# A change to a kernel

A Trainium2 kernel in raw Bass. Each change is traced through the code before it is run; then its result is given, and at the end why.

## The inputs

From the reference program:

~~~python
kernel_name = 'mk_metaformer_d1_conv_nhwc256_391ef7'
~~~

The reference program's inputs, by name, type and shape:

~~~text
x: float32 [4, 64, 64, 256]
L0_ffn_W_gat: float32 [256, 16]
L0_ffn_att_src: float32 [4, 4]
L0_ffn_att_dst: float32 [4, 4]
L0_ffn_b_gat: float32 [16]
L0_ffn_ln_gamma: float32 [16]
L0_ffn_ln_beta: float32 [16]
L0_ffn_W1: float32 [4, 256, 512]
L0_ffn_b1: float32 [4, 512]
L0_ffn_W2: float32 [4, 512, 256]
L0_ffn_b2: float32 [4, 256]
L0_ffn_edge_index: int32 [2, 1048576]
~~~

## The kernel

This version passes the check below. Parts that the changes do not touch are left out, as marked.

~~~python
import numpy as np
import concourse.bass as bass
from concourse import mybir
F32 = mybir.dt.float32
BF16 = mybir.dt.bfloat16
I32 = mybir.dt.int32
ALU = mybir.AluOpType
ACT = mybir.ActivationFunctionType
AX = mybir.AxisListType
P = 128
IMAGES, SIDE, D = 4, 64, 256
M = SIDE * SIDE
TOKENS = IMAGES * M
TILES = TOKENS // P
PAIRS = TILES // 2
PAIRS_OF_IMAGE = M // P // 2
DC = D // P
BANK = 512
CORR_CHUNKS = M // BANK
EXPERTS, HEADS, HID = 4, 4, 512
HC = HID // P
GAT = HEADS * EXPERTS
TAB = HEADS + GAT + HEADS
# ... lines 24 to 27 left out
EQ = 4
# ... lines 29 to 34 left out
MASKED = -1.0e30
SUPER = P
GROUPS = SUPER // 4
SCAT = 128
SCAT_SEMS = 8
SUM_SLOTS = 4
# ... lines 41 to 61 stand in the diff
          ((0, 1), (2, 4), (3, 8), (5, 6), (7, 12), (9, 10), (11, 13), (14, 15)),
          ((1, 3), (2, 5), (4, 8), (6, 9), (7, 11), (10, 13), (12, 14)),
          ((1, 2), (3, 5), (4, 11), (6, 8), (7, 9), (10, 12), (13, 14)),
          ((2, 3), (4, 5), (6, 7), (8, 9), (10, 11), (12, 13)),
# ... lines 66 to 114 left out
    for how, layer, block in plan:
# ... lines 116 to 138 left out
        before = layer
    return out, before, inside
LAYERS = [[(side + a, side + z) for side in (0, WIRES) for a, z in layer] for layer in layers()]
UP_TO_32 = len(LAYERS) - 7
SORT_PLAN = ([("corr", LAYERS[0], by_64)] + [("tile", x, by_64) for x in LAYERS[1:UP_TO_32]]
             + [("swapped", LAYERS[UP_TO_32], by_bit0)] + [("tile", x, by_bit0) for x in LAYERS[UP_TO_32 + 1:-2]])
LAST_PLAN = [("tile", LAYERS[-2], by_bit0), ("swapped", LAYERS[-1], no_block)]
MERGE_PLAN = ([("full", LAYERS[-2], by_bit3), ("tile", LAYERS[-1], by_bit3),
# ... lines 147 to 156 left out
NET_COLS = NET_AT[-1]
def ticks_of_round(plan, first):
    wires = len(SORT_PLAN)
# ... lines 160 to 173 stand in the diff
    r = np.arange(P)
    c[:, C_IDENT:C_IDENT + P] = np.eye(P)
    c[:, C_RANK:C_RANK + P] = (r[:, None] < r[None, :]) + BIG * np.eye(P)
    c[:, C_ONES:C_ONES + P] = 1.0
# ... lines 178 to 199 left out
STAGES = sort_stages()
N_STAGES = len(STAGES)
SPARSE = 4
N_FULL = N_STAGES - SPARSE
MERGES = sorted({p for p, _ in STAGES})
N_CARRIED = 2 * len(MERGES)
FIRST_MERGE = sum(p == WIRES for p, _ in STAGES)
# ... lines 207 to 212 left out
def first_of(p):
    return STAGES.index((p, p))
def edges_of(buf, p, which):
    w, at, apart = ((p // 4, 1, 5), (p // 8, 0, 15))[which]
    return buf.rearrange("p (n m w) -> p n m w", m=2 * p // w, w=w)[:, :, at::apart, :]
# ... lines 218 to 223 left out
    at = set(positions)
# ... lines 225 to 238 left out
        first = min(lo - n * apart for n, (_, lo, _) in enumerate(runs))
# ... lines 240 to 250 left out
        for step in range(1, STEP):
# ... lines 252 to 277 left out
TOP = 1 << (SPARSE - 1)
assert all(RANKS.index(q) == q // STEP for q in RANKS) and KEPT[1] == {M - 1} and KEPT[2] <= KEPT[TOP]
BROUGHT = {8: sorted(KEPT[8]), 4: sorted(KEPT[4] - KEPT[2]), 2: []}
class Tally:
    def __init__(self, engine, sem, base=0):
        self.engine, self.sem, self.base, self.n = engine, sem, base, 0
# ... lines 284 to 286 left out
    def wait(self):
        self.engine.wait_ge(self.sem, self.base + self.n)
# ... lines 289 to 293 left out
def build(nc, x, w_gat, att_src, att_dst, b_gat, ln_gamma, ln_beta, w1, b1, w2, b2, edges, consts, out):
    sb = nc.alloc_sbuf_tensor
    sem = nc.alloc_semaphore
    def scratch(name, shape, dt=F32):
        return nc.dram_tensor(name, shape, dt, kind="Internal").ap()
    settled = [sem(f"settled_{e}") for e in ("vector", "gpsimd", "sync", "tensor", "scalar")]
    xnt_d = scratch("xnt_d", [P, DC, TOKENS])
    hk_d = scratch("hk_d", [P, DC, TOKENS])
# ... lines 302 to 312 left out
    arena = sb("arena", [P, 10 * M], F32)
    xnt = arena[:, 6 * M:8 * M].rearrange("p (c m) -> p c m", c=DC)
    w1s = arena[:, 8 * M:9 * M].rearrange("p (e c f) -> p e c f", e=EXPERTS, c=DC)
    w2s = arena[:, 9 * M:10 * M].rearrange("p (e m f) -> p e m f", e=EXPERTS, m=HC)
# ... lines 317 to 323 stand in the diff
    ones_bf = sb("ones_bf", [P, P], BF16)
    iota_bf = sb("iota_bf", [P, 2, P], BF16)
    many = sb("many", [P, TILES], F32)
    last_row = sb("last_row", [P, TAB], F32)
# ... lines 328 to 330 left out
    psum = nc.alloc_psum_tensor("psum", [P, 8, BANK], F32)
# ... lines 332 to 334 left out
    def carve(first, shape, dt=F32):
# ... lines 336 to 346 left out
    b.arena, b.att_dst, b.att_src, b.b1, b.b1s, b.b2 = (
        arena, att_dst, att_src, b1, b1s, b2)
    b.b2s, b.b_gat, b.carve, b.chunk_tile_d, b.consts, b.counts = (
        b2s, b_gat, carve, chunk_tile_d, consts, counts)
    b.cst, b.edges, b.eps, b.gat, b.gathered_d, b.ident = (
        cst, edges, eps, gat, gathered_d, ident)
    b.iota, b.iota_bf, b.ln_beta, b.ln_gamma, b.loops_d, b.ones = (
        iota, iota_bf, ln_beta, ln_gamma, loops_d, ones)
    b.ones_bf, b.order_bf, b.out_t, b.place_d, b.psum, b.rank_bf = (
        ones_bf, order_bf, out_t, place_d, psum, rank_bf)
    b.sb, b.sem, b.settled, b.sorted_d, b.table_d, b.w1 = (
        sb, sem, settled, sorted_d, table_d, w1)
    b.w1s, b.w2, b.w2s, b.w_gat, b.words_d, b.wtab = (
        w1s, w2, w2s, w_gat, words_d, wtab)
    b.x2_d, b.x_t, b.xnt, b.xnt_d, b.y_d = (
        x2_d, x_t, xnt, xnt_d, y_d)
    b.hk_d, b.net, b.many, b.last_row = hk_d, net, many, last_row
# ... lines 364 to 370 left out
def prepare(nc, b):
    sem, carve, psum = b.sem, b.carve, b.psum
    const_in, weight_in = sem("const_in"), sem("weight_in")
# ... lines 374 to 381 left out
    stats_ready, std_ready, normed, turned, turned_copied = (
        sem("stats_ready"), sem("std_ready"), sem("normed"), sem("turned"), sem("turned_copied"))
# ... lines 384 to 386 left out
    at = 0
# ... lines 388 to 414 left out
    N_E = ECOLS // ECHUNK // 2
    SUBS = ECHUNK // 64
    N_X = TILES // 8
# ... lines 418 to 424 stand in the diff
                sp.dma_start(b.gat[:, n, :], v.rearrange("(o k) -> o k", o=1).broadcast_to([P, GAT])).then_inc(
                    const_in, 16)
            sp.dma_start(b.wtab[:, :, HEADS:HEADS + GAT], b.w_gat.rearrange("(c p) n -> p c n", p=P)).then_inc(
                const_in, 16)
# ... lines 429 to 434 left out
            for e in range(EXPERTS):
                with nc.allow_non_contiguous_dma("biases by hidden unit"):
                    sp.dma_start(b.b1s[:, e, :], b.b1[e].rearrange("(m p) -> p m", p=P)).then_inc(weight_in, 16)
            sp.dma_start(b.b2s[:], b.b2[:, :]).then_inc(weight_in, 16)
            for s in range(2):
                sp.dma_start(xs[s], x_q[s]).then_inc(x_in[s], 16)
            with sp.Fori(0, N_X) as i:
                for s in range(2):
# ... lines 443 to 445 left out
                    sp.dma_start(b.hk_d[:, :, bass.ds(tok, 512)], ht[s]).then_inc(xt_out[s], 16)
                    nxt = ((i * 2 + s + 2) % (TILES // 4))
                    sp.dma_start(xs[s], x_q[bass.ds(nxt, 1)].rearrange("o p q d -> (o p) q d")).then_inc(x_in[s], 16)
            sp.wait_ge(fill_out, 64)
            sp.wait_ge(weight_in, 16 * (EXPERTS + 1))
# ... lines 451 to 580 left out
def rank(nc, b):
    sem, carve, psum = b.sem, b.carve, b.psum
    RING = 4 * RING_GROUPS
    PAIR_OF_HOTS = 2 * SUPER * P
    flat = b.arena[:].bitcast(BF16)
# ... lines 586 to 588 left out
    at = PAIR_OF_HOTS // 2 + RING * P
# ... lines 590 to 607 left out
    carry = carve(at + 2760, [2, P])
# ... lines 609 to 618 left out
    before = carve(0, [CHUNK_COLS, P])
# ... lines 620 to 632 left out
        here, there = slot * SUPER * P + j * P, PAIR_OF_HOTS + (j - 1) % RING * P
        return flat[:, here:here + 2 * (there - here)].rearrange("p (two c) -> p two c", two=2)[:, :, 0:P]
    with nc.Block() as block:
# ... lines 636 to 786 left out
        def _(act):
# ... lines 788 to 802 left out
            with act.Fori(0, SUPERS // 2) as i:
                for s in range(2):
# ... lines 805 to 807 left out
                    nc.scalar.activation(count_bf, psum[:, 4, 0:P], ACT.Copy).then_inc(count_copied, 1)
                    act.wait_ge(carry_sum_ready, k + 1)
                    nc.scalar.activation(carry[0:1, 1 - s, :], psum[0:1, 7, 0:P], ACT.Copy).then_inc(carry_ready, 1)
                    steps_of(k + 1, 1 - s)
        @block.sync
        def _(sp):
# ... lines 814 to 824 left out
def pool_rows(nc, b):
    sem, carve, psum, sb = b.sem, b.carve, b.psum, b.sb
    keys = [b.arena[:, 2 * n * M:2 * (n + 1) * M] for n in range(2)]
    fresh = b.arena[:, 4 * M:6 * M]
    fresh_low = fresh[:, 2 * (M - LO):].rearrange("p (g m) -> p g m", g=2)
# ... lines 830 to 836 stand in the diff
    tt = sb("tt", [P, DC, 2 * P], F32)
    tab = sb("tab", [P, 2, TAB], F32)
    hid = sb("hid", [P, HC, 2 * P], F32)
    ys = sb("ys", [P, 2, D], F32)
# ... lines 841 to 848 left out
    hk_in, rows_in, weight_in = sem("hk_in"), sem("rows_in"), sem("ffn_weight_in")
    fe_ready = [sem(f"fe_ready{s}") for s in range(SLOTS)]
    fe_copied = [sem(f"fe_copied{s}") for s in range(SLOTS)]
    sorted_, carried = sem("sorted"), sem("carried")
    tailed = sem("tailed")
    resid_in, x2_ready, x2_out = sem("resid_in"), sem("x2_ready"), sem("x2_out")
    std_ready, tn_ready, tn_turned, tt_ready = sem("std2_ready"), sem("tn_ready"), sem("tn_turned"), sem("tt_ready")
    tab_ready, tab_copied, tab_out = sem("tab_ready"), sem("tab_copied"), sem("tab_out")
    hid_ready, gelu_ready, y_ready, y_copied = sem("hid_ready"), sem("gelu_ready"), sem("y_ready"), sem("y_copied")
    y_out = sem("y_out")
# ... lines 859 to 861 left out
    x_p = b.x_t.rearrange("(i g) p d -> i p g d", g=2)
    x2_p = b.x2_d.rearrange("(i g) p d -> i p g d", g=2)
    y_p = b.y_d.rearrange("(i g) p (e d) -> i p e g d", g=2, e=EXPERTS)
# ... lines 865 to 996 stand in the diff
            def down(i, e, n):
# ... lines 998 to 1005 stand in the diff
                if first:
# ... lines 1007 to 1048 stand in the diff
                dve.wait_ge(tailed, (i + 1) * SPARSE)
                dve.wait_ge(resid_in, (i + 1) * 16)
                t = Tally(dve, dve_step, base=i * STEPS)
                t.then(nc.vector.tensor_tensor(x2[:], x2[:], pooled[:], ALU.add))
# ... lines 1053 to 1061 left out
            def normalise(i):
# ... lines 1063 to 1068 left out
                last.then_inc(tn_ready, 1)
# ... lines 1070 to 1083 left out
            def sparse(i, s, k, after_first):
                source, target = both[(s - 1) % 2], both[s % 2]
                if s == N_FULL:
                    dve.wait_ge(sorted_, (i + 1) * 2 * N_FULL)
                    dve.wait_ge(carried, (i + 1) * N_CARRIED)
                else:
                    dve.wait_ge(tailed, i * SPARSE + (s - N_FULL))
                if k == 1 and after_first:
                    dve.wait_ge(tn_turned, i)
                for ops, other, op in zip(RANK_OPS if k == 1 else SPARSE_OPS[k], (k, -k), (ALU.max, ALU.min)):
                    for runs in ops:
                        to = pooled[:, :, runs[2]:runs[2] + runs[5]] if k == 1 else covered(target, runs, 0, True)
                        last = nc.vector.tensor_tensor(to, covered(source, runs, 0, k < TOP),
                                                       covered(source, runs, other, k < TOP), op)
                for q in [M - 1] if k == 1 else BROUGHT[k]:
                    at, to = place(q) if k < TOP else q, place(q)
# ... lines 1100 to 1102 left out
            def compare(source, target, p, k):
                hi_in, lo_in = compared(source, p, k)
                hi_out, lo_out = compared(target, p, k)
                nc.vector.tensor_tensor(hi_out, hi_in, lo_in, ALU.max)
                return nc.vector.tensor_tensor(lo_out, hi_in, lo_in, ALU.min)
# ... lines 1108 to 1111 left out
            def bring_together(source, target, g):
                for n in range(0, M // 1024, 2):
                    hi_in, lo_in = block_of(source, n, g), block_of(source, n + 1, g)
                    at = g * M + n * 1024
# ... lines 1116 to 1122 stand in the diff
                        sparse(i, s, k, after_first)
                        continue
                    source, target = keys[(s - 1) % 2], keys[s % 2]
                    whole = edge if s < FIRST_MERGE else 2 * M
# ... lines 1127 to 1134 stand in the diff
                            across = (p, k) in ((1024, 1024), (1024, 512)) or s == FIRST_MERGE
                            dve.wait_ge(sorted_, (i * N_FULL + s) * 2 + (0 if across else h - 1))
                            if h == 0 and k in (p // 4, p // 16):
# ... lines 1138 to 1191 stand in the diff
            def turn(i):
# ... lines 1193 to 1272 stand in the diff
                        pool.wait_ge(scattered[k], i * (2 * per_sem * 16) + (s * per_sem * 16 if s else 0))
                    pool.sem_inc(b.settled[1], 1)
                    col = (i * 2 + s) * SCAT
# ... lines 1276 to 1292 left out
def segment_max(nc, b):
    sem, carve, psum = b.sem, b.carve, b.psum
    N = SUM_SLOTS
    R = range(N)
    MOST = (MAX_CHUNKS + N) // N
    table = carve(0, [TILES, TAB])
    top = carve(TILES * TAB, [TILES, HEADS])
    at = TILES * (TAB + HEADS)
# ... lines 1301 to 1304 left out
    source = [carve(at + 16 * s + 4, [EQ], I32) for s in R]
# ... lines 1306 to 1323 left out
    spread_ready, turned = of_slots("spread_ready"), of_slots("turned")
# ... lines 1325 to 1431 left out
    sem, carve, psum = b.sem, b.carve, b.psum
    W = HEADS + GAT
    table = carve(0, [TILES, TAB])
    top = carve(TILES * TAB, [TILES, HEADS])
    at = TILES * (TAB + HEADS)
# ... lines 1437 to 1462 left out
    info_step, low_ready, hot_ready, turned, copied, looked_up, z_step, exp_ready, value_ready, summed, added = (
        sem_("info_step"), sem_("low_ready"), sem_("hot_ready"), sem_("turned"), sem_("copied"), sem_("looked_up"),
        sem_("z_step"), sem_("exp_ready"), sem_("value_ready"), sem_("summed"), sem_("added"))
# ... lines 1466 to 1592 left out
    sem, carve, psum = b.sem, b.carve, b.psum
    W = HEADS + GAT
    table = carve(0, [TILES, TAB])
    at = TILES * (TAB + HEADS)
# ... lines 1597 to 1610 left out
    place = carve(at + 6784, [TILES, EXPERTS])
# ... lines 1612 to 1614 left out
    step, own_ready, own_exp, var_ready, std_ready, less_ready, gate_exp = (
        sem("route_step"), sem("own_ready"), sem("own_exp"), sem("route_var_ready"), sem("route_std_ready"),
        sem("less_ready"), sem("gate_exp"))
# ... lines 1618 to 1679 left out
    Q, SLOTS = 2, 3
# ... lines 1681 to 1688 left out
    ROUNDS = TILES // Q
# ... lines 1690 to 1757 left out
~~~

## The check

Each version is built for the chip and then run in the instruction-level simulator with its race detector on. The run must end, and the outputs must be finite and agree with the reference within bounds. A version can fail by a data race, a semaphore race, a deadlock, NaN or inf, wrong values, a read of memory that it has not written, or a refusal by the build. The simulator fills memory that was never written with NaN and refuses most reads of bytes that still belong to an earlier tile. The race detector takes semaphore waits and drains, with what follows from them, as order. Queue order serves between TensorE's matmuls and transposes, except in the row-tile case below; on another engine it does not order a compute instruction's write after an earlier compute instruction's read, whatever the distance. It also counts as data races, when nothing orders them, two engines on one PSUM bank and 32-partition quadrant, reads included; two matmuls from different row tiles of one tiling mode into one bank and quadrant; and two Pool instructions in which different Q7 cores both read or both write the same 16 partitions, the cores being counted from each operand's start partition. A wait on an engine's compute instruction covers its earlier compute instructions. Most reads of SBUF or PSUM bytes last written under another tensor's name are refused, padding included.

## Change 1, to the kernel above

~~~diff
--- before.py
+++ after.py
@@ -41,21 +41,23 @@
 RING_GROUPS, LAG = 4, 2
 HI_AT = 7 * M + M // 2
 LOW_AT = HI_AT + (ECOLS + SUPER) // 2
-C_IDENT, C_RANK, C_ONES, C_IOTA = 0, P, 2 * P, 3 * P
-C_DIAG = 5 * P
+C_IDENT, C_IOTA = 0, P
+C_LIFT = C_IOTA + 2 * P
+C_MEET = C_LIFT + 1
+C_KEPT = C_MEET + 1
+C_RANK, C_ONES = C_KEPT, C_KEPT + P
+C_DIAG = C_ONES + P
 C_FOLD = C_DIAG + 64
 C_CID = C_FOLD + 16
 C_WINDOW = C_CID + CHUNK_COLS
 C_BEFORE = C_WINDOW + 2 * P - 1
 C_PICK = C_BEFORE + 3 * GROUPS
-C_LIFT = C_PICK + GROUPS
-C_MEET = C_LIFT + 1
-C_ALL = C_MEET + 1
+C_ALL = C_PICK + GROUPS
 C_NET = C_ALL
 WIRES = P
 HALF = WIRES // 2
 UNIT_GROUPS = 4
-SLOTS = 2
+SLOTS = 3
 SORT16 = (((0, 5), (1, 4), (2, 12), (3, 13), (6, 7), (8, 9), (10, 15), (11, 14)),
           ((0, 2), (1, 10), (3, 6), (4, 7), (5, 14), (8, 11), (9, 12), (13, 15)),
           ((0, 8), (1, 3), (2, 11), (4, 13), (5, 9), (6, 10), (7, 15), (12, 14)),
@@ -160,14 +162,49 @@
     at = [NET_AT[n] for n in list(range(wires)) + list(range(first, first + len(plan)))]
     out = [(how, a, layer == halving(2 * WIRES, WIRES)) for (how, layer, _), a in zip(SORT_PLAN + plan, at)]
     return out + [("wires", NET_AT[wires], False)]
-MERGED_ROUNDS = 1
-LO = MERGED_ROUNDS * SLOTS * UNIT_GROUPS * WIRES
-ROUNDS = M // WIRES // UNIT_GROUPS // SLOTS
-FRONT = [ticks_of_round(MERGE_PLAN, len(SORT_PLAN) + 1 + len(LAST_PLAN)) if j < MERGED_ROUNDS else
-         ticks_of_round(LAST_PLAN, len(SORT_PLAN) + 1) for j in range(ROUNDS)]
-TICK_OF = [(j, t) for j in range(ROUNDS) for t in range(len(FRONT[j]))]
-PER_PAIR = len(TICK_OF)
-LAST_FIRST = PER_PAIR - len(FRONT[-1]) + 1
+UNITS = M // WIRES // UNIT_GROUPS
+UNIT_KEYS = UNIT_GROUPS * WIRES
+MERGED_UNITS = 4
+PLAIN_UNITS = UNITS - MERGED_UNITS
+LO = MERGED_UNITS * UNIT_KEYS
+BODY_PAIRS = SLOTS
+PLAIN_TICKS = ticks_of_round(LAST_PLAN, len(SORT_PLAN) + 1)
+MERGED_TICKS = ticks_of_round(MERGE_PLAN, len(SORT_PLAN) + 1 + len(LAST_PLAN))
+BEHIND = 10
+class Stream:
+    def __init__(self, slot):
+        self.entries, self.after_corr, self.after_pair, self.first_wires = [], [], [], []
+        for r in range(BODY_PAIRS):
+            corr = None
+            for u in range(UNITS):
+                if (r * UNITS + u) % SLOTS == slot:
+                    ticks = PLAIN_TICKS if u < PLAIN_UNITS else MERGED_TICKS
+                    corr = len(self.entries) + 1
+                    self.entries += [(r, u, t) for t in range(len(ticks))]
+            self.after_corr.append(corr)
+            self.after_pair.append(len(self.entries))
+def ticks_of_unit(u):
+    return PLAIN_TICKS if u < PLAIN_UNITS else MERGED_TICKS
+STREAMS = [Stream(s) for s in range(SLOTS)]
+BODY = len(STREAMS[0].entries)
+assert all(len(x.entries) == BODY for x in STREAMS)
+def half_tick(h):
+    x, s = divmod(h, SLOTS)
+    n = x - s * BEHIND
+    return s, -(n // BODY), n % BODY
+def found(r, u, t):
+    for h in range(SLOTS * (BODY + SLOTS * BEHIND)):
+        s, n = h % SLOTS, h // SLOTS - h % SLOTS * BEHIND
+        if n >= 0 and STREAMS[s].entries[n % BODY] == (r, u, t):
+            return h
+FIRST_WIRES = [found(r, 0, len(PLAIN_TICKS) - 1) for r in range(BODY_PAIRS)]
+LAST_WIRES = [max(found(r, u, len(ticks_of_unit(u)) - 1) for u in range(UNITS)) for r in range(BODY_PAIRS)]
+LAST_CORR = [max(found(r, u, 0) for u in range(UNITS)) for r in range(BODY_PAIRS)]
+NEXT_CORR = [min(found((r + 1) % BODY_PAIRS, u, 0) for u in range(UNITS)) + (r == BODY_PAIRS - 1) * SLOTS * BODY
+             for r in range(BODY_PAIRS)]
+for r in range(BODY_PAIRS):
+    assert LAST_WIRES[r] < FIRST_WIRES[(r + 1) % BODY_PAIRS] + (r == BODY_PAIRS - 1) * SLOTS * BODY
+    assert LAST_CORR[r] < NEXT_CORR[r]
 C_TOTAL = C_NET + NET_COLS
 def shape_constants():
     c = np.zeros((P, C_TOTAL), np.float32)
@@ -317,7 +354,7 @@
     b1s = sb("b1s", [P, EXPERTS, HC], F32)
     b2s = sb("b2s", [EXPERTS, D], F32)
     wtab = sb("wtab", [P, DC, TAB], F32)
-    cst = sb("cst", [P, C_ALL], F32)
+    cst = sb("cst", [P, max(C_ALL, C_KEPT + UNIT_GROUPS * 2 * P)], F32)
     net = sb("net", [P, NET_COLS], F32)
     gat = sb("gat", [P, 5, GAT], F32)
     rank_bf = sb("rank_bf", [P, P], BF16)
@@ -418,7 +455,7 @@
     with nc.Block() as block:
         @block.sync
         def _(sp):
-            sp.dma_start(b.cst[:], b.consts[:, 0:C_ALL]).then_inc(const_in, 16)
+            sp.dma_start(b.cst[:, 0:C_ALL], b.consts[:, 0:C_ALL]).then_inc(const_in, 16)
             sp.dma_start(b.net[:], b.consts[:, C_NET:]).then_inc(const_in, 16)
             for n, v in enumerate((b.att_src.rearrange("h e -> (h e)"), b.att_dst.rearrange("h e -> (h e)"), b.b_gat,
                                    b.ln_gamma, b.ln_beta)):
@@ -830,7 +867,8 @@
     fresh_high = fresh[:, 0:2 * (M - LO)].rearrange("p (g m) -> p g m", g=2)
     both = [b.arena[:, 2 * n * M:2 * (n + 1) * M].rearrange("p (g m) -> p g m", g=2) for n in range(2)]
     rows = sb("rows", [P, DC, 2 * P], F32)
-    z = [sb(f"z{s}", [P, UNIT_GROUPS, 2 * P], F32) for s in range(SLOTS)]
+    z = [sb(f"z{s}", [P, UNIT_GROUPS, 2 * P], F32)[:] for s in range(SLOTS - 1)]
+    z.append(b.cst[:, C_KEPT:C_KEPT + UNIT_GROUPS * 2 * P].rearrange("p (n q) -> p n q", n=UNIT_GROUPS))
     pooled = sb("pooled", [P, 2, D], F32)
     x2 = sb("x2", [P, 2, D], F32)
     tn = pooled
@@ -865,132 +903,139 @@
     tab_p = b.table_d.rearrange("(i g p) f -> i p g f", g=2, p=P)
     def of(view, i):
         return view[bass.ds(i, 1)].rearrange("o p g d -> (o p) g d")
-    TURNS = 3
-    ALONE_TO = 2 + (PAIRS - 3) % TURNS
+    TURNS = BODY_PAIRS
     assert (PAIRS - 1) % TURNS == 0
-    ADD_AT, DEV_AT, NORM_AT = 4, 7, 8
-    TURN_TICK, TAB_TICK, EXPERT_TICK, EXPERT_TICKS = 24, 27, 31, 20
-    GELU_AFTER, DOWN_AFTER, OUT_AFTER = 3, 6, 9
+    BODIES = PAIRS // TURNS
+    ADD_AT, NORM_AT = 4, 8
+    DEV_AT, TURN_AT, TABLE_AT, EXPERT_AT, EXPERT_APART = 33, 54, 60, 69, 45
+    GELU_AFTER, DOWN_AFTER, OUT_AFTER = 4, 16, 23
     STEPS = 8
-    FRONT_STEPS = N_STAGES - 2
-    FRESH_READ = FIRST_MERGE + 1 if LO > 0 else 1
-    def ticks_of(step):
-        at = [min(PER_PAIR * n // FRONT_STEPS, PER_PAIR) for n in (step, step + 1)]
-        return list(range(*at))
+    H_BODY = SLOTS * BODY
+    def at_half_tick(h):
+        for r in range(BODY_PAIRS):
+            for back in range(2):
+                place = h + back * H_BODY - FIRST_WIRES[r]
+                if 0 <= place < EXPERT_AT + EXPERTS * EXPERT_APART:
+                    yield r, back, place
+    def wires_done(engine, body, r):
+        for s in range(SLOTS):
+            engine.wait_ge(fe_copied[s], body * BODY + STREAMS[s].after_pair[r])
     with nc.Block() as block:
         @block.sync
         def _(sp):
             def load_rows(i):
                 sp.dma_start(rows[:], b.xnt_d[:, :, bass.ds(i * (2 * P), 2 * P)]).then_inc(rows_in, 16)
-            def first_stages_done(i):
+            def corr_done(i):
+                body, r = divmod(i, BODY_PAIRS)
                 for s in range(SLOTS):
-                    sp.wait_ge(fe_ready[s], i * PER_PAIR + LAST_FIRST)
-            def stores(i):
+                    sp.wait_ge(fe_ready[s], body * BODY + STREAMS[s].after_corr[r])
+            def load_next(i):
+                if i + 1 < PAIRS:
+                    corr_done(i)
+                    if (i + 1) % PAIRS_OF_IMAGE == 0:
+                        image = (i + 1) // PAIRS_OF_IMAGE
+                        sp.dma_start(b.xnt[:], b.hk_d[:, :, image * M:(image + 1) * M]).then_inc(hk_in, 16)
+                    load_rows(i + 1)
+            def store_y(i, e):
+                sp.wait_ge(y_copied, i * EXPERTS + (e + 1))
+                sp.dma_start(of(y_p[:, :, e], i), ys[:]).then_inc(y_out, 16)
+            def store_rest(i):
                 sp.wait_ge(x2_ready, i + 1)
                 sp.dma_start(of(x2_p, i), x2[:]).then_inc(x2_out, 16)
+                sp.wait_ge(x2_out, (i + 1) * 16)
+                sp.wait_ge(tn_ready, i + 1)
+                sp.dma_start(x2[:], of(x_p, (i + 1) % PAIRS)).then_inc(resid_in, 16)
                 sp.wait_ge(tab_copied, i + 1)
                 sp.dma_start(of(tab_p, i), tab[:]).then_inc(tab_out, 16)
-                for e in range(EXPERTS):
-                    sp.wait_ge(y_copied, i * EXPERTS + (e + 1))
-                    sp.dma_start(of(y_p[:, :, e], i), ys[:]).then_inc(y_out, 16)
-                nxt = (i + 1) % PAIRS
-                sp.wait_ge(x2_out, (i + 1) * 16)
-                sp.wait_ge(tn_ready, i + 1)
-                sp.dma_start(x2[:], of(x_p, nxt)).then_inc(resid_in, 16)
             sp.dma_start(b.xnt[:], b.hk_d[:, :, 0:M]).then_inc(hk_in, 16)
             load_rows(0)
             sp.dma_start(x2[:], of(x_p, 0)).then_inc(resid_in, 16)
             for e in range(EXPERTS):
                 sp.dma_start(b.w1s[:, e], b.w1[e].rearrange("(c p) f -> p c f", p=P)).then_inc(weight_in, 16)
                 sp.dma_start(b.w2s[:, e], b.w2[e].rearrange("(m p) f -> p m f", p=P)).then_inc(weight_in, 16)
-            for i in range(2):
-                first_stages_done(i)
-                load_rows(i + 1)
-            for image in range(1, IMAGES + 1):
-                first = PAIRS_OF_IMAGE * (image - 1) - 3 + (image > 1)
-                with sp.Fori(max(first, 0), PAIRS_OF_IMAGE * image - 3) as i:
-                    stores(i)
-                    first_stages_done(i + 2)
-                    load_rows(i + 3)
-                if image < IMAGES:
-                    i = PAIRS_OF_IMAGE * image - 3
-                    stores(i)
-                    first_stages_done(i + 2)
-                    sp.dma_start(b.xnt[:], b.hk_d[:, :, image * M:(image + 1) * M]).then_inc(hk_in, 16)
-                    load_rows(i + 3)
-            for i in range(PAIRS - 3, PAIRS):
-                stores(i)
+            for i in range(3):
+                load_next(i)
+            for i in range(PAIRS):
+                store_rest(i)
+                store_y(i, 0)
+                store_y(i, 1)
+                load_next(i + 3)
+                store_y(i, 2)
+                store_y(i, 3)
             sp.wait_ge(resid_in, 16 * (PAIRS + 1))
             sp.wait_ge(x2_out, 16 * PAIRS)
             sp.wait_ge(tab_out, 16 * PAIRS)
             sp.wait_ge(y_out, 16 * PAIRS * EXPERTS)
         @block.tensor
         def _(pe):
-            def front(i, tick, s):
-                j, t = TICK_OF[tick]
-                how, at, _ = FRONT[j][t]
-                if tick == 0 and s == 0:
-                    pe.wait_ge(hk_in, (i // PAIRS_OF_IMAGE + 1) * 16)
-                    pe.wait_ge(rows_in, (i + 1) * 16)
-                if not (isinstance(i, int) and i == 0 and tick == 0):
-                    pe.wait_ge(fe_copied[s], i * PER_PAIR + tick)
+            def front(body, s, n):
+                r, u, t = STREAMS[s].entries[n]
+                how, at, _ = ticks_of_unit(u)[t]
+                pair = body * BODY_PAIRS + r
+                if how == "corr":
+                    pe.wait_ge(hk_in, (pair // PAIRS_OF_IMAGE + 1) * 16)
+                    pe.wait_ge(rows_in, (pair + 1) * 16)
+                if not (isinstance(body, int) and body == 0 and n == 0):
+                    pe.wait_ge(fe_copied[s], body * BODY + n)
                     if how in ("tile", "swapped"):
                         pe.sem_inc(b.settled[3], 1)
                 bank = psum[:, 2 * s:2 * s + 2, :]
-                flat = z[s][:].rearrange("p n q -> p (n q)")
+                flat = z[s].rearrange("p n q -> p (n q)")
                 if how == "corr":
-                    for n in range(UNIT_GROUPS):
-                        key = ((j * SLOTS + s) * UNIT_GROUPS + n) * WIRES
+                    for m in range(UNIT_GROUPS):
+                        key = (u * UNIT_GROUPS + m) * WIRES
                         for c in range(DC):
-                            last = nc.tensor.matmul(bank[:, n // 2, n % 2 * 2 * P:(n % 2 + 1) * 2 * P],
+                            last = nc.tensor.matmul(bank[:, m // 2, m % 2 * 2 * P:(m % 2 + 1) * 2 * P],
                                                     b.xnt[:, c, key:key + WIRES], rows[:, c, :],
                                                     start=(c == 0), stop=(c == DC - 1))
                 elif how == "tile":
-                    for r in range(2):
-                        rr = slice(r * HALF, (r + 1) * HALF)
-                        for n in range(2):
-                            last = nc.tensor.matmul(psum[n * HALF:(n + 1) * HALF, 2 * s + r, :],
-                                                    b.net[rr, at:at + HALF], flat[rr, n * BANK:(n + 1) * BANK],
+                    for q in range(2):
+                        rr = slice(q * HALF, (q + 1) * HALF)
+                        for m in range(2):
+                            last = nc.tensor.matmul(psum[m * HALF:(m + 1) * HALF, 2 * s + q, :],
+                                                    b.net[rr, at:at + HALF], flat[rr, m * BANK:(m + 1) * BANK],
                                                     start=True, stop=True)
                 elif how == "swapped":
-                    for r in range(2):
-                        for n in range(2):
-                            nn = slice(n * HALF, (n + 1) * HALF)
-                            last = nc.tensor.matmul(bank[:, n, :], b.net[nn, at + r * WIRES:at + (r + 1) * WIRES],
-                                                    flat[nn, r * BANK:(r + 1) * BANK], start=(r == 0), stop=(r == 1))
+                    for q in range(2):
+                        for m in range(2):
+                            mm = slice(m * HALF, (m + 1) * HALF)
+                            last = nc.tensor.matmul(bank[:, m, :], b.net[mm, at + q * WIRES:at + (q + 1) * WIRES],
+                                                    flat[mm, q * BANK:(q + 1) * BANK], start=(q == 0), stop=(q == 1))
                 elif how == "full":
-                    for n in range(2):
-                        last = nc.tensor.matmul(bank[:, n, :], b.net[:, at:at + WIRES], flat[:, n * BANK:(n + 1) * BANK],
+                    for m in range(2):
+                        last = nc.tensor.matmul(bank[:, m, :], b.net[:, at:at + WIRES], flat[:, m * BANK:(m + 1) * BANK],
                                                 start=True, stop=True)
                 else:
                     for g in range(2):
-                        for n in range(UNIT_GROUPS):
-                            place = n % 2 * 2 + n // 2 if j < MERGED_ROUNDS else n
+                        for m in range(UNIT_GROUPS):
+                            place = m % 2 * 2 + m // 2 if u >= PLAIN_UNITS else m
                             last = nc.tensor.matmul(bank[:, g, place * WIRES:(place + 1) * WIRES],
-                                                    z[s][:, n, g * P:(g + 1) * P], b.net[:, at:at + WIRES],
+                                                    z[s][:, m, g * P:(g + 1) * P], b.net[:, at:at + WIRES],
                                                     start=True, stop=True)
                 last.then_inc(fe_ready[s], 1)
             def turned(i):
                 pe.wait_ge(tn_ready, i + 1)
+                if not (isinstance(i, int) and i == 0):
+                    pe.wait_ge(y_copied, i * EXPERTS)
                 for c in range(DC):
                     for g in range(2):
-                        last = nc.tensor.transpose(psum[:, 4, (2 * c + g) * P:(2 * c + g + 1) * P],
+                        last = nc.tensor.transpose(psum[:, 6, (2 * c + g) * P:(2 * c + g + 1) * P],
                                                    tn[:, g, c * P:(c + 1) * P], b.ident)
                 last.then_inc(tn_turned, 1)
             def table(i):
                 pe.wait_ge(tt_ready, i + 1)
                 for g in range(2):
                     for c in range(DC):
-                        last = nc.tensor.matmul(psum[:, 5, g * TAB:(g + 1) * TAB], tt[:, c, g * P:(g + 1) * P],
+                        last = nc.tensor.matmul(psum[:, 7, g * TAB:(g + 1) * TAB], tt[:, c, g * P:(g + 1) * P],
                                                 b.wtab[:, c, :], start=(c == 0), stop=(c == DC - 1))
                 last.then_inc(tab_ready, 1)
             def up(i, e, m):
                 if m == 0 and e == 0:
                     pe.wait_ge(tab_copied, i + 1)
                 elif m == 0:
-                    pe.wait_ge(gelu_ready, (i * EXPERTS + e) * HC)
+                    pe.wait_ge(y_copied, i * EXPERTS + e)
                 for c in range(DC):
-                    last = nc.tensor.matmul(psum[:, 4 + m // 2, m % 2 * 2 * P:(m % 2 + 1) * 2 * P],
+                    last = nc.tensor.matmul(psum[:, 6 + m // 2, m % 2 * 2 * P:(m % 2 + 1) * 2 * P],
                                             b.w1s[:, e, c, m * P:(m + 1) * P], tt[:, c, :], start=(c == 0),
                                             stop=(c == DC - 1))
                 last.then_inc(hid_ready, 1)
@@ -998,8 +1043,6 @@
                 g, first = n // 2, n % 2 * 2
                 if n == 0:
                     pe.wait_ge(gelu_ready, (i * EXPERTS + (e + 1)) * HC)
-                    if e > 0 or not (isinstance(i, int) and i == 0):
-                        pe.wait_ge(y_copied, i * EXPERTS + e)
                 for m in (first, first + 1):
                     nc.tensor.matmul(psum[:, 6 + g, 0:D], hid[:, m, g * P:(g + 1) * P], b.w2s[:, e, m, :],
                                      start=(m == 0), stop=False)
@@ -1007,42 +1050,41 @@
                     last = nc.tensor.matmul(psum[:, 6 + g, 0:D], b.ident[0:EXPERTS, e:e + 1].broadcast_to([EXPERTS, P]),
                                             b.b2s[:, :], start=False, stop=True)
                     last.then_inc(y_ready, 1)
-            def ffn_piece(i, tick, half):
-                if half == 0 and tick == TURN_TICK:
+            def ffn_piece(i, place):
+                if place == TURN_AT:
                     turned(i)
-                if half == 0 and tick == TAB_TICK:
+                if place == TABLE_AT:
                     table(i)
                 for e in range(EXPERTS):
-                    at = tick - EXPERT_TICK - e * EXPERT_TICKS
-                    if 0 <= at < HC // 2:
-                        up(i, e, 2 * at + half)
-                    if DOWN_AFTER <= at < DOWN_AFTER + 2:
-                        down(i, e, 2 * (at - DOWN_AFTER) + half)
-            def period(i, has_next, has_last):
-                for tick in range(PER_PAIR):
-                    for half in range(SLOTS):
-                        if has_next:
-                            front(i + 1, tick, half)
-                        if has_last:
-                            ffn_piece(i - 1, tick, half)
-            for tick in range(PER_PAIR):
-                for s in range(SLOTS):
-                    front(0, tick, s)
-            period(0, True, False)
-            pe.wait_ge(weight_in, 32 * EXPERTS)
-            for i in range(1, ALONE_TO):
-                period(i, True, True)
-            with pe.Fori(0, (PAIRS - 1 - ALONE_TO) // TURNS) as n:
-                for r in range(TURNS):
-                    period(n * TURNS + (ALONE_TO + r), True, True)
-            period(PAIRS - 1, False, True)
-            turned(PAIRS - 1)
-            table(PAIRS - 1)
-            for e in range(EXPERTS):
-                for m in range(HC):
-                    up(PAIRS - 1, e, m)
-                for n in range(4):
-                    down(PAIRS - 1, e, n)
+                    at = place - EXPERT_AT - e * EXPERT_APART
+                    if 0 <= at < HC:
+                        if at == 0 and e == 0 and isinstance(i, int):
+                            pe.wait_ge(weight_in, 32 * EXPERTS)
+                        up(i, e, at)
+                    if DOWN_AFTER <= at < DOWN_AFTER + 4:
+                        down(i, e, at - DOWN_AFTER)
+            def half_ticks(body):
+                for h in range(H_BODY):
+                    s, back, n = half_tick(h)
+                    if not isinstance(body, int) or 0 <= (body - back) * BODY_PAIRS + STREAMS[s].entries[n][0] < PAIRS:
+                        front(body - back, s, n)
+                    for r, back, place in at_half_tick(h):
+                        pair = (body - back) * BODY_PAIRS + (r - 2)
+                        if not isinstance(body, int) or 0 <= pair < PAIRS - 2:
+                            ffn_piece(pair, place)
+            half_ticks(0)
+            with pe.Fori(1, BODIES) as n:
+                half_ticks(n)
+            for body in range(BODIES, BODIES + 2):
+                half_ticks(body)
+            for i in (PAIRS - 2, PAIRS - 1):
+                turned(i)
+                table(i)
+                for e in range(EXPERTS):
+                    for m in range(HC):
+                        up(i, e, m)
+                    for n in range(4):
+                        down(i, e, n)
         @block.vector
         def _(dve):
             def residual(i):
@@ -1116,7 +1158,11 @@
                     nc.vector.tensor_tensor(target[:, at:at + 1024], hi_in, lo_in, ALU.max)
                     last = nc.vector.tensor_tensor(target[:, at + 1024:at + 2048], hi_in, lo_in, ALU.min)
                 return last
-            def sort(i, after_first):
+            def carry(source, target, to, p, which, i, s):
+                dve.wait_ge(sorted_, (i * N_FULL + (s + 1)) * 2)
+                nc.vector.tensor_copy(edges_of(target[:, 0:to], p, which),
+                                      edges_of(source[:, 0:to], p, which)).then_inc(carried, 1)
+            def sort(i, body, in_body, after_first):
                 edge = 2 * (M - LO)
                 for s, (p, k) in enumerate(STAGES):
                     if s >= N_FULL:
@@ -1127,8 +1173,7 @@
                     for h in range(2):
                         here = slice(h * whole // 2, (h + 1) * whole // 2)
                         if s == 0 and h == 0:
-                            for n in range(SLOTS):
-                                dve.wait_ge(fe_copied[n], (i + 1) * PER_PAIR)
+                            wires_done(dve, body, in_body)
                             if after_first:
                                 dve.wait_ge(tailed, i * SPARSE)
                         elif s > 0:
@@ -1138,54 +1183,60 @@
                                 dve.wait_ge(carried, i * N_CARRIED + carried_before(s))
                         if s == 0:
                             last = compare(fresh[:, here], target[:, here], p, k)
-                        elif s == FIRST_MERGE and h == 1:
-                            old, new = slice(here.start, edge), slice(edge, 2 * M)
-                            compare(source[:, old], target[:, old], p, k)
-                            last = compare(fresh[:, new], target[:, new], p, k)
+                        elif s == FIRST_MERGE:
+                            old, new = slice(here.start, min(edge, here.stop)), slice(max(edge, here.start), here.stop)
+                            if old.start < old.stop:
+                                last = compare(source[:, old], target[:, old], p, k)
+                            if new.start < new.stop:
+                                last = compare(fresh[:, new], target[:, new], p, k)
                         elif (p, k) == (1024, 1024):
                             last = bring_together(source, target, h)
                         else:
                             last = compare(source[:, here], target[:, here], p, k)
                         last.then_inc(sorted_, 1)
+                        for which in range(2):
+                            if h == 0 and k == p >> (which + 1):
+                                f = first_of(p)
+                                carry(keys[f % 2], keys[(f + 1) % 2], whole, p, which, i, f)
                     if after_first and s == ADD_AT:
                         residual(i - 1)
                     if after_first and s == NORM_AT:
                         normalise(i - 1)
-            sort(0, False)
+            sort(0, 0, 0, False)
             with dve.Fori(0, (PAIRS - 1) // TURNS) as n:
                 for r in range(TURNS):
-                    sort(n * TURNS + (1 + r), True)
+                    sort(n * TURNS + (1 + r), n + (1 + r) // BODY_PAIRS, (1 + r) % BODY_PAIRS, True)
             residual(PAIRS - 1)
             normalise(PAIRS - 1)
         @block.scalar
         def _(act):
-            def front(i, tick):
-                j, t = TICK_OF[tick]
-                how, _, meet = FRONT[j][t]
-                for s in range(SLOTS):
-                    act.wait_ge(fe_ready[s], i * PER_PAIR + (tick + 1))
-                    bank = psum[:, 2 * s:2 * s + 2, :]
-                    flat = z[s][:].rearrange("p n q -> p (n q)").rearrange("p (n q) -> p n q", n=2)
-                    if how == "corr" and j < MERGED_ROUNDS:
-                        for n in range(2):
-                            last = nc.scalar.activation(flat[:, n, :], bank[:, n, :], ACT.Abs,
-                                                        bias=b.cst[:, C_LIFT:C_LIFT + 1],
-                                                        scale=(1.0 - 2.0 * n) / D)
-                    elif how == "corr":
-                        last = nc.scalar.activation(flat, bank, ACT.Abs, bias=b.cst[:, C_LIFT:C_LIFT + 1],
-                                                    scale=1.0 / D)
-                    elif how == "wires":
-                        if tick + 1 == len(FRONT[0]) and s == 0 and not (isinstance(i, int) and i == 0):
-                            act.wait_ge(sorted_, ((i - 1) * N_FULL + FRESH_READ) * 2)
-                        at = (j * SLOTS + s) * UNIT_GROUPS * WIRES
-                        to, at = (fresh_low, at) if at < LO else (fresh_high, at - LO)
-                        last = nc.scalar.activation(to[:, :, at:at + UNIT_GROUPS * WIRES], bank, ACT.Copy,
-                                                    bias=-1.0)
-                    elif meet:
-                        last = nc.scalar.activation(flat, bank, ACT.Abs, bias=b.cst[:, C_MEET:C_MEET + 1])
-                    else:
-                        last = nc.scalar.activation(flat, bank, ACT.Abs)
-                    last.then_inc(fe_copied[s], 1)
+            def front(body, s, n):
+                r, u, t = STREAMS[s].entries[n]
+                how, _, meet = ticks_of_unit(u)[t]
+                pair = body * BODY_PAIRS + r
+                act.wait_ge(fe_ready[s], body * BODY + (n + 1))
+                bank = psum[:, 2 * s:2 * s + 2, :]
+                flat = z[s].rearrange("p n q -> p (n q)").rearrange("p (n q) -> p n q", n=2)
+                if how == "corr" and u >= PLAIN_UNITS:
+                    for m in range(2):
+                        last = nc.scalar.activation(flat[:, m, :], bank[:, m, :], ACT.Abs,
+                                                    bias=b.cst[:, C_LIFT:C_LIFT + 1],
+                                                    scale=(1.0 - 2.0 * m) / D)
+                elif how == "corr":
+                    last = nc.scalar.activation(flat, bank, ACT.Abs, bias=b.cst[:, C_LIFT:C_LIFT + 1],
+                                                scale=1.0 / D)
+                elif how == "wires":
+                    if not (isinstance(body, int) and body == 0 and r == 0):
+                        read = 1 if u < PLAIN_UNITS else FIRST_MERGE + 1
+                        act.wait_ge(sorted_, ((pair - 1) * N_FULL + read) * 2)
+                    to, at = (fresh_high, u * UNIT_KEYS) if u < PLAIN_UNITS else (
+                        fresh_low, (u - PLAIN_UNITS) * UNIT_KEYS)
+                    last = nc.scalar.activation(to[:, :, at:at + UNIT_KEYS], bank, ACT.Copy, bias=-1.0)
+                elif meet:
+                    last = nc.scalar.activation(flat, bank, ACT.Abs, bias=b.cst[:, C_MEET:C_MEET + 1])
+                else:
+                    last = nc.scalar.activation(flat, bank, ACT.Abs)
+                last.then_inc(fe_copied[s], 1)
             def deviation(i):
                 act.wait_ge(dve_step, i * STEPS + 3)
                 nc.scalar.activation(std[:], var[:], ACT.Sqrt).then_inc(std_ready, 1)
@@ -1193,80 +1244,62 @@
                 act.wait_ge(tn_turned, i + 1)
                 if not (isinstance(i, int) and i == 0):
                     act.wait_ge(y_ready, i * EXPERTS * 2)
-                nc.scalar.activation(tt[:].rearrange("p c t -> p (c t)"), psum[:, 4, :], ACT.Copy).then_inc(tt_ready, 1)
+                nc.scalar.activation(tt[:].rearrange("p c t -> p (c t)"), psum[:, 6, :], ACT.Copy).then_inc(tt_ready, 1)
             def table(i):
                 act.wait_ge(tab_ready, i + 1)
                 act.wait_ge(tab_out, i * 16)
-                nc.scalar.activation(tab[:].rearrange("p g f -> p (g f)"), psum[:, 5, 0:2 * TAB], ACT.Copy).then_inc(
+                nc.scalar.activation(tab[:].rearrange("p g f -> p (g f)"), psum[:, 7, 0:2 * TAB], ACT.Copy).then_inc(
                     tab_copied, 1)
-            def hidden(i, e):
-                act.wait_ge(hid_ready, (i * EXPERTS + (e + 1)) * HC)
-                if e > 0 or not (isinstance(i, int) and i == 0):
+            def hidden(i, e, m):
+                act.wait_ge(hid_ready, (i * EXPERTS + e) * HC + (m + 1))
+                if m == 0 and (e > 0 or not (isinstance(i, int) and i == 0)):
                     act.wait_ge(y_ready, (i * EXPERTS + e) * 2)
-                for m in range(HC):
-                    nc.scalar.activation(hid[:, m, :], psum[:, 4 + m // 2, m % 2 * 2 * P:(m % 2 + 1) * 2 * P],
-                                         ACT.Gelu, bias=b.b1s[:, e, m:m + 1]).then_inc(gelu_ready, 1)
+                nc.scalar.activation(hid[:, m, :], psum[:, 6 + m // 2, m % 2 * 2 * P:(m % 2 + 1) * 2 * P],
+                                     ACT.Gelu, bias=b.b1s[:, e, m:m + 1]).then_inc(gelu_ready, 1)
             def expert_out(i, e):
                 act.wait_ge(y_ready, (i * EXPERTS + (e + 1)) * 2)
                 if e > 0 or not (isinstance(i, int) and i == 0):
                     act.wait_ge(y_out, (i * EXPERTS + e) * 16)
                 nc.scalar.activation(ys[:], psum[:, 6:8, 0:D], ACT.Copy).then_inc(y_copied, 1)
-            def carry(i, p, which):
-                s = first_of(p)
-                act.wait_ge(sorted_, (i * N_FULL + (s + 1)) * 2)
-                to = 2 * (M - LO) if s < FIRST_MERGE else 2 * M
-                nc.scalar.activation(edges_of(keys[(s + 1) % 2][:, 0:to], p, which),
-                                     edges_of(keys[s % 2][:, 0:to], p, which), ACT.Copy).then_inc(carried, 1)
-            def ffn_piece(i, tick):
-                if tick == TURN_TICK + 1:
+            def ffn_piece(i, place):
+                if place == DEV_AT:
+                    deviation(i)
+                if place == TURN_AT + 2:
                     turn(i)
-                if tick == TAB_TICK + 1:
+                if place == TABLE_AT + 2:
                     table(i)
                 for e in range(EXPERTS):
-                    at = tick - EXPERT_TICK - e * EXPERT_TICKS
-                    if at == GELU_AFTER:
-                        hidden(i, e)
+                    at = place - EXPERT_AT - e * EXPERT_APART
+                    if GELU_AFTER <= at < GELU_AFTER + 2 * HC and (at - GELU_AFTER) % 2 == 0:
+                        hidden(i, e, (at - GELU_AFTER) // 2)
                     if at == OUT_AFTER:
                         expert_out(i, e)
-            def period(i, has_next, has_last):
-                for s, (p, k) in enumerate(STAGES):
-                    ticks = ticks_of(s)
-                    middle = len(ticks) // 2
-                    for tick in ticks[:middle]:
-                        if has_next:
-                            front(i + 1, tick)
-                        if has_last:
-                            ffn_piece(i - 1, tick)
-                    for which in range(2):
-                        if k == p >> (which + 1):
-                            carry(i, p, which)
-                    for tick in ticks[middle:]:
-                        if has_next:
-                            front(i + 1, tick)
-                        if has_last:
-                            ffn_piece(i - 1, tick)
-                    if has_last and s == DEV_AT:
-                        deviation(i - 1)
-            for tick in range(PER_PAIR):
-                front(0, tick)
-            period(0, True, False)
-            for i in range(1, ALONE_TO):
-                period(i, True, True)
-            with act.Fori(0, (PAIRS - 1 - ALONE_TO) // TURNS) as n:
-                for r in range(TURNS):
-                    period(n * TURNS + (ALONE_TO + r), True, True)
-            period(PAIRS - 1, False, True)
-            deviation(PAIRS - 1)
-            turn(PAIRS - 1)
-            table(PAIRS - 1)
-            for e in range(EXPERTS):
-                hidden(PAIRS - 1, e)
-                expert_out(PAIRS - 1, e)
+            def half_ticks(body):
+                for h in range(H_BODY):
+                    s, back, n = half_tick(h)
+                    if not isinstance(body, int) or 0 <= (body - back) * BODY_PAIRS + STREAMS[s].entries[n][0] < PAIRS:
+                        front(body - back, s, n)
+                    for r, back, place in at_half_tick(h):
+                        pair = (body - back) * BODY_PAIRS + (r - 2)
+                        if not isinstance(body, int) or 0 <= pair < PAIRS - 2:
+                            ffn_piece(pair, place)
+            half_ticks(0)
+            with act.Fori(1, BODIES) as n:
+                half_ticks(n)
+            for body in range(BODIES, BODIES + 2):
+                half_ticks(body)
+            for i in (PAIRS - 2, PAIRS - 1):
+                deviation(i)
+                turn(i)
+                table(i)
+                for e in range(EXPERTS):
+                    for m in range(HC):
+                        hidden(i, e, m)
+                    expert_out(i, e)
         @block.gpsimd
         def _(pool):
             per_sem = SCAT // SCAT_SEMS
-            for s in range(SLOTS):
-                pool.wait_ge(fe_copied[s], PER_PAIR)
+            wires_done(pool, 0, 0)
             with pool.Fori(0, ECOLS // SCAT // 2) as i:
                 for s in range(2):
                     for k in range(SCAT_SEMS):
~~~

### Trace

1. The diff, in order.
- Constants: C_* offsets move so that C_IDENT, C_IOTA, C_LIFT, C_MEET come first; C_KEPT = 386; SLOTS goes from 2 to 3.
- Plan: rounds become UNITS = 8 of 512 keys, 4 plain and 4 merged, LO = 2048; `Stream`, `half_tick` and asserts are new.
- `cst` may grow to 1410 columns; its DMA now fills `0:C_ALL`.
- `z[2]` is a view of `cst` from C_KEPT.
- SP: `load_next`, `store_y`, `store_rest`, new issue order; rows_in, hk_in, y_out, tab_out, resid_in.
- PE: front uses banks 0-5, FFN uses banks 6 and 7; a per-half-tick schedule.
- DVE: `carry` moves here from ACT; FIRST_MERGE split by `edge`.
- ACT: same schedule; `hidden` per m; merged and plain `wires` waits.
- Pool: `wires_done(pool, 0, 0)`.

2. Streams. Unit index r*8+u modulo 3 picks the slot. Slot 0 has u = 0,3,6,1,4,7,2,5; slot 1 has 1,4,7,2,5,0,3,6; slot 2 has 2,5,0,3,6,1,4,7. Each slot carries every u once, so with p = len(PLAIN_TICKS) and q = len(MERGED_TICKS) each BODY is 4p+4q and the equality assert holds. S = p+q below.

3. Size of S. `layers()` is left out. The passing code ran `expert_out` at tick 31+60+9 = 100 of PER_PAIR = 3p+q, so 3p+q ≥ 101. The new assert LAST_WIRES[0] < FIRST_WIRES[1] compares slot 1's u7, x = p+2q+9, with slot 2's u0, x = 2p+q+19, so it needs q < p+10. Then 4p+10 > 101 gives p ≥ 23. LAST_PLAN has two entries and MERGE_PLAN at least two, so q ≥ p and S ≥ 46. A 28-layer network of 128 wires would give p = 29; with q about 38, S is about 67.

4. `z[2]` in `cst`: is it read before being written? `corr` on ACT writes all 1024 columns before the first `tile` matmul, under the same tensor name. LIFT (384), MEET (385) and IDENT lie below 386, so they survive. Whether a later phase reads the overlaid constants stands in lines left out. The tail of `cst` past C_ALL has ACT as its first writer.

5. PSUM banks. Front slot s uses 2s and 2s+1, so 0-5; FFN uses 6-7. `turned` overwrites bank 6 after `pe.wait_ge(y_copied, i * EXPERTS)`, which covers the previous pair's copies. `up` for e > 0 waits y_copied, and `down` waits all four GELUs. `hidden(m)` now waits only hid_ready m+1 while `up(m+1)` can write the same bank 6. In the steady schedule `up` sits at places 69-72 and `hidden(0)` at 73, after ACT has waited for fe_ready of a front that PE issued after `up(3)`; a wait covers earlier TensorE instructions, so it closes there.

6. The same question in the tail: `for i in (PAIRS - 2, PAIRS - 1)` issues `up(0..3)` with no fronts between. `hidden(i,e,0)` needs only the first hid_ready, and `up(i,e,1)` writes bank 6, columns 256-511, while ACT reads bank 6. Nothing orders them. The Trainium skill's PSUM page makes two engines on one bank and quadrant a collision even at disjoint columns. This is a fault, near the end of `pool_rows`.

7. DVE. At FIRST_MERGE, edge = 4096: h=0 compares old 0:4096 and h=1 compares fresh 4096:8192, so `last` is always set. `carry` waits `sorted_` for both halves of the first stage; that stage's increments are earlier on DVE itself. Later stages wait `carried`. ACT's `wires` for pair j wait on sort(j-1), stage 0 or FIRST_MERGE; sort(j-1) waits wires of j-1, issued earlier by LAST_WIRES < FIRST_WIRES. `deviation(j-2)` at place 33 lies before pair j's merged wires, so sort(j-1) can pass its normalise. No cycle here.

8. SP at the start. `load_next(0..2)` comes before any store. `load_next(2)` waits corr of pair 2, whose last unit (u7, slot 2) is at h = 3(4p+3q+20)+2 = 12p+9q+62. FIRST_WIRES[2] = 3(3p+3q-1+10)+1 = 9S+28. The corr is at place 3p+34, 121 for p = 29. ACT must not need a y store before that: `expert_out(0,0)` at place 92 has i = 0 within body 0 or waits y_out 0; `expert_out(0,1)` at 137 waits 16. For p = 29 this passes.

9. SP, first trip of the store loop, i = 0: `store_rest(0)`, `store_y(0, 0)`, `store_y(0, 1)`, then `load_next(i + 3)` = load_next(3), then `store_y(i, 2)`. load_next(3) begins with `corr_done(3)`: body 1, r 0, so slot 1 must reach fe_ready[1] ≥ BODY + after_corr[0] = BODY + p+q+1. That is unit 7 of pair 3, n = p+q, x = S+10, global half-tick 3·4S + 3(S+10)+1 = 15S+31.

10. Does ACT need `store_y(0, 2)` before then? `expert_out(0,3)` is at place 69+135+23 = 227 of pair 0, whose FFN is keyed to r = 2 of body 0: global half-tick 9S+28+227 = 9S+255. It executes `act.wait_ge(y_out, (i * EXPERTS + e) * 16)` = 48. Only `store_y` increments y_out, and two stores have been issued: 32.

11. Compare: 15S+31 exceeds 9S+255 when S > 37, and S ≥ 46. With S = 67 it is 1036 against 858. So ACT is stuck at `expert_out(0,3)`. PE's corr of pair 3 unit 7 first waits `pe.wait_ge(fe_copied[s], body * BODY + n)`, a copy that ACT issues three half-ticks earlier, still about 175 half-ticks past the stuck point. PE can run ahead of ACT by only one tick per slot. SP waits PE at corr_done(3), PE waits ACT, ACT waits SP. The cycle is closed.

12. Could another engine release y_out or fe_copied? fe_copied is incremented only by ACT's `front`, y_out only by `store_y`. Both queues run in order, and SP's wait blocks everything after it. The former code issued all four `store_y` before `first_stages_done(i + 2)`, so it had no such cycle.

13. Weighing. The SP/PE/ACT cycle is met in body 1, on every schedule, for pair 0. The bank 6 race of step 6 lies in the tail, after this stop, and is not reached. The run should hang with y_out at 32 and ACT waiting for 48.

Verdict before the run: it deadlocks (chance of passing: 4 in 100).

### Result

The version deadlocked.

~~~text
DeadlockException: Deadlock detected!
simulate(): machine quiescent with 9 timeline(s) still parked — deadlock:
  Core 0: PE waits for ACT, ACT waits for SP, SP waits for PE.
  The program has branches, so an instruction said to be still to come may never run.
  Core 0: PE is stuck at I-13349 (EventSemaphore, just before kernel.py:995): fe_copied1 (Sem159) is 267 and must be >= 268. ACT I-24555 (Activation, kernel.py:1238) adds 1 on each pass of its loop, and ACT is stuck in that loop at I-24826; 365 more instructions would add to it.
  Core 0: ACT is stuck at I-24826 (Activation, kernel.py:1263): y_out (Sem178) is 32 and must be >= 48. SP I-7019 (DMACopy, kernel.py:941) would add 16, but comes 2 instructions after I-7016, where SP is stuck; 253 more instructions would add to it.
  Core 0: SP is stuck at I-7016 (EventSemaphore, just before kernel.py:927): fe_ready0 (Sem155) is 279 and must be >= 313. PE I-12819 (Matmult, kernel.py:988) adds 1 on each pass of its loop, and PE is stuck in that loop at I-13349; 347 more instructions would add to it.
  Core 0: PL is stuck at I-28741 (EventSemaphore, just before kernel.py:1452): barrier_Pool_Activation_PE_DVE_SP_gather (Sem96) is 0 and must be >= 4. ACT I-28732 (Drain, just before kernel.py:142
~~~

## Trying a fix

Steps 9 to 11 found it: SP I-7016 waits in `load_next(3)` for fe_ready0 313, PE for fe_copied1 268, ACT for y_out 48. The look-ahead must drop one pair, as `store_y(0, 2)` comes behind. Step 6's bank 6 race is mended in `hidden`.

~~~diff
--- before.py
+++ after.py
@@ -954,5 +954,5 @@
                 sp.dma_start(b.w1s[:, e], b.w1[e].rearrange("(c p) f -> p c f", p=P)).then_inc(weight_in, 16)
                 sp.dma_start(b.w2s[:, e], b.w2[e].rearrange("(m p) f -> p m f", p=P)).then_inc(weight_in, 16)
-            for i in range(3):
+            for i in range(2):
                 load_next(i)
             for i in range(PAIRS):
@@ -960,5 +960,5 @@
                 store_y(i, 0)
                 store_y(i, 1)
-                load_next(i + 3)
+                load_next(i + 2)
                 store_y(i, 2)
                 store_y(i, 3)
@@ -1252,5 +1252,5 @@
                     tab_copied, 1)
             def hidden(i, e, m):
-                act.wait_ge(hid_ready, (i * EXPERTS + e) * HC + (m + 1))
+                act.wait_ge(hid_ready, (i * EXPERTS + e) * HC + (m // 2 * 2 + 2))
                 if m == 0 and (e > 0 or not (isinstance(i, int) and i == 0)):
                     act.wait_ge(y_ready, (i * EXPERTS + e) * 2)
~~~

The counts give p = 28, q = 36. The last corr of pair 2 is at half-tick 722, the outputs of pair 0 at 696, 741, 786 and 831, the first corr of pair 3 at 768. `load_next(2)` between the second and third store fits, and the other two residues fit likewise. Every row block is still loaded once. The new `hid_ready` count covers both matmuls of a bank. Left-out readers of the overlaid constants and the moved `carry` remain the risk. Chance of passing: 83 in 100.

The patched version passed the check.

The run confirms that the order of loads and stores ends the deadlock and that no other fault shows in the simulator; the patched version was not run on a chip. The `hidden` hunk had no run alone, so no run shows its need; it rests on step 6's reading of the code. The load comes one pair later, and in the tail GELU no longer overlaps its bank's other `up`. The forecast's "both matmuls of a bank" are two `up` calls, four matmuls.

## Why change 1 failed

The rule comes from the code: each queue stops at its unmet `wait_ge`, so a wait may stand before a store only if it can be met without that store. Here it could not: ACT needs `store_y(0, 2)` before the copies without which PE cannot reach the last corr of pair 3. Before the change, all four stores came ahead of `first_stages_done(i + 2)`. A chip would hang too; the Trainium skill's page on debugging hangs names an unsatisfiable set of semaphore waits as a usual cause.

The trace in hindsight. The verdict was right, and steps 9 to 11 decided it. Step 3 guessed from left-out `layers()`: "p = 29; with q about 38" and "S is about 67"; the message's counts fit 28, 36 and 64. Its "needs q < p+10" should be q ≤ p+10, since slot 1 precedes slot 2 at equal ticks; p ≥ 23 still follows. Step 11's "1036 against 858" becomes 991 against 831, and its "about 175" becomes 157. Step 8's place 121 becomes 118, still before 137.

Step 6's bank 6 race in the tail was not reached, so no run shows it. In the patched version `m // 2 * 2 + 2` waits for both `up` calls that write the bank. Step 4's constants stay on left-out lines, but the passing run reports no fault from them.

To carry over. When loads and stores share one in-order queue and a load moves ahead of stores, ask whether its wait can be met without the stores behind it. Where the wait depends on an engine that also needs those stores, compare the two points in that engine's order of work. If the wait depends on no such engine and on none of those stores, a store behind it does not keep it from being met.
